# A change to a kernel

A Trainium2 kernel in raw Bass. Each change is traced through the code before it is run; then its result is given, and at the end why.

## The inputs

From the reference program:

~~~python
kernel_name = 'mk_vit_tower_cls_d2_tok_img768_r4_c0331a'
~~~

The reference program's inputs, by name, type and shape:

~~~text
x: float32 [4, 3, 64, 64]
cls_tok: float32 [1, 1, 192]
L0_tok_W0: float32 [64, 48]
L0_tok_b0: float32 [64]
L0_tok_W1: float32 [64, 192]
L0_tok_b1: float32 [64]
L0_tok_W2: float32 [64, 768]
L0_tok_b2: float32 [64]
L0_tok_Wf: float32 [192, 192]
L0_tok_bf: float32 [192]
L0_tok_idx0: int32 [4096]
L0_tok_idx1: int32 [1024]
L0_tok_idx2: int32 [256]
L0_attn_sc_token: float32 [1, 196, 192]
L0_attn_W_qkv: float32 [192, 576]
L0_attn_W_proj: float32 [192, 192]
L0_attn_b_proj: float32 [192]
L0_ffn_phi: float32 [192, 32, 32]
L0_ffn_scale: float32 [1]
L0_ffn_w1: float32 [32, 192, 768]
L0_ffn_b1: float32 [32, 768]
L0_ffn_w2: float32 [32, 768, 192]
L0_ffn_b2: float32 [32, 192]
L1_attn_w_in: float32 [576, 192]
L1_attn_b_in: float32 [576]
L1_attn_w_sf: float32 [576, 3]
L1_attn_b_sf: float32 [576]
L1_attn_h: float32 [48, 512]
L1_attn_norm_w: float32 [192]
L1_attn_w_out: float32 [192, 192]
L1_attn_b_out: float32 [192]
L1_ffn_router_w: float32 [192, 8]
L1_ffn_wi: float32 [8, 192, 768]
L1_ffn_wo: float32 [8, 768, 192]
~~~

## The kernel

This version passes the check below. Parts that the changes do not touch are left out, as marked.

~~~python
from contextlib import ExitStack
import concourse.bass as bass
from concourse import mybir
STAGES = 5
P = 128
B = 4
D = 192
DC = 2
DK = D // DC
NP_ = 256
JT = NP_ // P
TAIL = B * JT
NT = TAIL + 1
L = NP_ + 1
QUAD = 32
# ... lines 16 to 21 left out
AXX = mybir.AxisListType.X
ds = bass.ds
def bc(ap, axis, n):
    v = ap.unsqueeze(axis)
    return v.broadcast_to([*v.shape[:axis], n, *v.shape[axis + 1:]])
# ... lines 27 to 30 left out
        self.ps = ctx.enter_context(nc.psum_tensor("banks", [P, 8, 512], F32))
        self.ident = self.sb("ident", [P, P])
        self.h = self.sb("h", [P, NT, D])
        self.xn = self.sb("xn", [P, NT, D])
        self.xt = self.sb("xt", [DK, DC, NT * P])
# ... lines 36 to 40 left out
        self.ones = self.sb("ones", [P, P])
        self.s_half, self.s_ones = self.sem("half_ready"), self.sem("ones_ready")
        self.preload = []
        self.s_ident = self.sem("ident_loaded")
    def sb(self, name, shape, dt=F32, ctx=None):
        return (ctx or self.ctx).enter_context(self.nc.sbuf_tensor(name, shape, dt))
    def sem(self, name):
        s = self.nc.alloc_semaphore(name=name)
        if self.in_stage:
            self.stage_sems.append(s)
        return s
class Norm:
# ... lines 53 to 59 left out
        self.turned = k.sem(f"{tag}_norm_turned")
        self.xt_ready = k.sem(f"{tag}_norm_xt_ready")
# ... lines 62 to 78 left out
    def tensor(self, pe, src_ready=None):
        k = self.k
        src_ready = src_ready or self.normed
        for t in range(NT):
            pe.wait_ge(src_ready, t + 1)
            for c in range(DC):
                at = (t % 2) * 2 * P + c * P
# ... lines 86 to 88 left out
    def scalar(self, act):
        k = self.k
        for g in range((NT + 1) // 2):
            n = min(2, NT - 2 * g)
            act.wait_ge(self.turned, 2 * g + n)
            act.activation(
                k.xt[:, :, 2 * g * P:(2 * g + n) * P].rearrange("p c (t q) -> p t c q", t=n),
                k.ps[0:DK, g, 0:2 * n * P].rearrange("p (t c q) -> p t c q", t=n, c=DC),
                ACT.Copy).then_inc(self.xt_ready, 1)
NORM_BANKS = (NT + 1) // 2
# ... lines 99 to 102 left out
def stage_tok(k, a):
    nc, ps = k.nc, k.ps
    with ExitStack() as st:
        def sb(name, shape, dt=F32):
            return k.sb(name, shape, dt, st)
# ... lines 108 to 133 left out
        cls_in = k.sem("tok_cls_loaded")
# ... lines 135 to 144 left out
        with nc.Block() as block:
            @block.sync
            def _(sp):
# ... lines 148 to 150 left out
                sp.dma_start(k.ident[:, :], a["ident"]).then_inc(k.s_ident, 16)
# ... lines 152 to 161 left out
                for b in range(B):
                    sp.dma_start(k.h[QUAD * b:QUAD * b + 1, TAIL, :], a["cls"]).then_inc(cls_in, 16)
                for dst, src, loaded in k.preload:
                    sp.dma_start(dst, src).then_inc(loaded, 16)
                sp.wait_ge(cls_in, 16 * B)
            @block.gpsimd
            def _(pool):
                pool.memset(k.h[:, TAIL, :], 0.0).then_inc(cls_zero, 1)
                pool.memset(k.half[:, :], -0.5).then_inc(k.s_half, 1)
                pool.memset(k.ones[:, :], 1.0).then_inc(k.s_ones, 1)
# ... lines 172 to 185 left out
            def _(pe):
# ... lines 187 to 206 left out
                for b in range(B):
                    mm = pe.transpose(ps[0:96, 5, b * P:(b + 1) * P],
                                      g1b[:, b, :], k.ident[:, :])
# ... lines 210 to 220 left out
                for i in range(2):
                    pe.wait_ge(by0, i + 1)
                    for b in range(B):
                        mm = pe.transpose(ps[0:48, i, b * P:(b + 1) * P],
                                          g0b[:, i, b, :], k.ident[:, :])
# ... lines 226 to 232 left out
                for t in range(TAIL):
                    b, j = t // JT, t % JT
# ... lines 235 to 241 left out
            def _(act):
                for i in range(2):
                    act.wait_ge(tr2, i + 1)
                    act.activation(x2t[:, i, :, :].rearrange("p b q -> p (b q)"), ps[0:48, i, :],
                                   ACT.Copy).then_inc(xt2, 1)
                act.wait_ge(zm2, 1)
                for i in range(2):
                    act.activation(z2[:, 2 * i:2 * i + 2, :].rearrange("p b d -> p (b d)"),
                                   ps[0:16, 3 + i, 0:2 * D], ACT.Copy).then_inc(zr2, 1)
                act.wait_ge(zm1, 1)
                for i in range(2):
                    act.activation(z1[0:64, 2 * i:2 * i + 2, :].rearrange("p b d -> p (b d)"),
                                   ps[0:64, 6 + i, 0:2 * D], ACT.Copy).then_inc(zr1, 1)
                act.wait_ge(ym0, 2)
                act.activation(y0t[:, 512:1024], ps[0:E_TOK, 5, :], ACT.Identity,
                               bias=tb[:, 0:1]).then_inc(yr0[1], 1)
            @block.vector
            def _(dve):
                dve.wait_ge(ym2, 1)
                dve.tensor_scalar(y2t[:, :], ps[0:E_TOK, 2, 0:64], tb[:, 2:3], None,
                                  ALU.add).then_inc(yr2, 1)
# ... lines 263 to 269 left out
                dve.tensor_scalar(y1t[:, :], ps[0:E_TOK, 2, 256:512], tb[:, 1:2], None,
                                  ALU.add).then_inc(yr1, 1)
                for i in range(2):
                    dve.wait_ge(got0[i], 256)
                    dve.tensor_copy(g0b[:, i, :, :].rearrange("p b (g c) -> p b g c", c=3),
                                    g0[:, i, :, :].rearrange("p g (b c) -> p b g c", b=B)
                                    ).then_inc(by0, 1)
                for i in range(2):
                    dve.wait_ge(tr0, i + 1)
                    dve.tensor_copy(
                        x0t[:, :].rearrange("p (b j q) -> p b j q", b=B, j=2)[:, :, i, :],
                        ps[0:48, i, :].rearrange("p (b q) -> p b q", b=B)).then_inc(xt0, 1)
                dve.wait_ge(ym0, 1)
                dve.tensor_scalar(y0t[:, 0:512], ps[0:E_TOK, 2, :], tb[:, 0:1], None,
                                  ALU.add).then_inc(yr0[0], 1)
                for b in range(B):
                    dve.wait_ge(hm, JT * (b + 1))
                    dve.tensor_copy(k.h[:, JT * b:JT * b + JT, :].rearrange("p t d -> p (t d)"),
                                    ps[:, (3, 4, 6, 7)[b], 0:JT * D]).then_inc(hr, 1)
def store(k, out):
    stored = k.sem("out_stored")
    with k.nc.Block() as block:
        @block.sync
        def _(sp):
            for b in range(B):
                sp.dma_start(out[b, 1:L, :].rearrange("(j p) d -> p j d", p=P),
                             k.h[:, JT * b:JT * (b + 1), :]).then_inc(stored, 16)
                sp.dma_start(out[b, 0:1, :], k.h[QUAD * b:QUAD * b + 1, TAIL, :]).then_inc(stored, 16)
            sp.wait_ge(stored, 16 * 2 * B)
# ... lines 299 to 536 stand in the diff
    def rows(w):
        return w.reshape(DC, DK, -1).transpose(1, 0, 2)
    def quarters(w):
        o = np.zeros((D, HEADS, QUAD), w.dtype)
# ... lines 541 to 555 stand in the diff
ES = EX * SL
HID = 768
HJ = HID // P
R = P // SL
EC = EX // R
L2_TINY = 1e-24
def alloc_soft(k, a, st):
    k.w1 = [k.sb(f"soft_w1_{r}", [DK, DC, HID], F32, st) for r in range(R)]
    k.w2 = [k.sb(f"soft_w2_{r}", [P, HJ, D], F32, st) for r in range(R)]
    k.b1 = k.sb("soft_b1", [P, EX, HJ], F32, st)
    k.b2 = k.sb("soft_b2", [EX, D], F32, st)
    k.scale = k.sb("soft_scale", [DK, 1], F32, st)
    k.s_w = [k.sem(f"soft_w_loaded{r}") for r in range(R)]
    k.s_soft = k.sem("soft_small_loaded")
    k.preload += [(k.b1[:, :, :], a["sb1"], k.s_soft), (k.b2[:, :], a["sb2"], k.s_soft),
                  (k.scale[:, :], a["sscale"].broadcast_to([DK, 1]), k.s_soft)]
    for r in range(R):
        k.preload += [(k.w1[r][:, :, :], a["sw1"][r], k.s_w[r]), (k.w2[r][:, :, :], a["sw2"][r], k.s_w[r])]
def stage_soft(k, a):
    nc, ps = k.nc, k.ps
    with ExitStack() as st:
        slots = k.sb("slots", [DK, DC, EX, B * SL], F32, st)
        cwt = k.sb("combine_t", [P, EC, NT * P], F32, st)
        cst = k.sb("expert_share_t", [EX, NT * P], F32, st)
        soft_dispatch(k, a, slots, cwt, cst)
        soft_experts(k, a, slots, cwt, cst)
def soft_dispatch(k, a, slots, cwt, cst):
    nc, ps = k.nc, k.ps
    ORDER = [TAIL, *range(TAIL)]
    with ExitStack() as st:
        def sb(name, shape, dt=F32):
            return k.sb(name, shape, dt, st)
# ... lines 588 to 609 left out
        norm = Norm(k, "soft")
# ... lines 611 to 615 left out
        logit, me_r, ngm_r, sub, exped, f0_r = (
            k.sem(f"soft_{n}") for n in ("logits", "expert_max", "max", "shifted", "exp", "max_factor"))
        se_r, fs_r, zi_r, f_r, cs_r, dw_r, cw_r, g_r = (
            k.sem(f"soft_{n}") for n in ("sums", "weighted_sums", "zinv", "f", "share", "dw", "cw", "g"))
# ... lines 620 to 622 left out
        with nc.Block() as block:
# ... lines 624 to 627 left out
            def _(pool):
                pool.memset(half[:, :], -0.5).then_inc(half_r, 1)
                norm.gpsimd(pool)
# ... lines 631 to 635 left out
                for n, t in enumerate(ORDER):
# ... lines 637 to 641 left out
                    pool.tensor_tensor(cw[:, n % 2, :].rearrange("p (e s) -> p e s", e=EX),
                                       ex[:, n % 2, :].rearrange("p (e s) -> p e s", e=EX),
                                       bc(f[:, t, :], 2, SL), ALU.mult).then_inc(cw_r, 1)
            @block.tensor
            def _(pe):
                pe.wait_ge(sq_r, 2)
                for c in range(2):
                    for d in range(DC):
                        mm = pe.matmul(ps[0:DK, 5 + c, :], k.ones[0:DK, 0:DK],
# ... lines 651 to 654 left out
                pe.wait_ge(norm.xt_ready, NORM_BANKS)
# ... lines 656 to 664 left out
                def turn(n):
                    pe.wait_ge(cw_r, n + 1)
                    if n >= 1:
                        pe.wait_ge(cwt_r, 2 * n)
                    for e in range(EC):
                        mm = pe.transpose(ps[:, 4 + e // 4, (e % 4) * P:(e % 4 + 1) * P],
                                          cw[:, n % 2, e * P:(e + 1) * P], k.ident[:, :])
                    mm.then_inc(cw_t, 1)
                def slot_inputs(b):
                    pe.wait_ge(dw_r, 2 * b + 3)
                    for q in range(4):
# ... lines 676 to 684 left out
                        row = slice(QUAD * b, QUAD * b + 1)
# ... lines 686 to 701 left out
            def _(act):
# ... lines 703 to 705 left out
                for t in range(NT):
                    act.wait_ge(norm.normed, t + 1)
                    act.activation(dw[:, 0, 0:D], k.xn[:, t, :], ACT.Square,
                                   accum_out=ss[:, t:t + 1]).then_inc(ss_r, 1)
                    act.wait_ge(ss_r, t + 1)
                norm.scalar(act)
                for n in range(NT):
                    t = ORDER[n]
                    act.wait_ge(sub, n + 1)
                    act.activation(ex[:, n % 2, :], ex[:, n % 2, :], ACT.Exp).then_inc(exped, 1)
                    act.wait_ge(ngm_r, n + 1)
                    act.activation(f0[:, t, :], me[:, t, :], ACT.Exp,
                                   bias=ngm[:, t:t + 1]).then_inc(f0_r, 1)
                    act.wait_ge(cw_t, n + 1)
                    for c in range(2):
                        act.activation(cwt[:, 4 * c:4 * c + 4, t * P:(t + 1) * P],
                                       ps[:, 4 + c, :].rearrange("p (e q) -> p e q", e=4),
                                       ACT.Copy).then_inc(cwt_r, 1)
# ... lines 724 to 737 left out
            def _(dve):
# ... lines 739 to 754 left out
                def shift(n):
# ... lines 756 to 766 left out
                    dve.tensor_reduce(ngm[:, t:t + 1], me[:, t, :], AXX, ALU.max,
                                      negate=True).then_inc(ngm_r, 1)
# ... lines 769 to 794 left out
def soft_experts(k, a, slots, cwt, cst):
    nc, ps = k.nc, k.ps
    with ExitStack() as st:
# ... lines 798 to 803 left out
        with nc.Block() as block:
# ... lines 805 to 812 left out
            def _(pe):
# ... lines 814 to 847 left out
                for b in range(B):
                    at = TAIL * P + QUAD * b
# ... lines 850 to 854 left out
            def _(act):
                with act.Fori(0, EC) as i:
                    for r in range(R):
                        for j in range(HJ):
                            if j % 3 == 0:
                                act.wait_ge(l1, (i * R + r) * 2 + j // 3 + 1)
                            ins = act.activation(
                                hid[:, r % 2, j, :],
                                ps[:, 2 * (r % 2) + j // 3, (j % 3) * P:(j % 3 + 1) * P], ACT.Gelu,
                                bias=k.b1[:, ds(i * R + r, 1), j])
# ... lines 865 to 867 left out
            def _(dve):
# ... lines 869 to 876 left out
                for g in range(TAIL // 2):
                    dve.wait_ge(comb, 2 * g + 2)
                    hh = k.h[:, 2 * g:2 * g + 2, :].rearrange("p t d -> p (t d)")
                    dve.tensor_tensor(hh, hh, ps[:, g, 0:2 * D], ALU.add).then_inc(added, 1)
                for b in range(B):
                    dve.wait_ge(comb_c, b + 1)
                    hh = k.h[QUAD * b:QUAD * b + 1, TAIL, :]
# ... lines 884 to 909 left out
def hyena_inputs(k, a, xs):
    nc, ps = k.nc, k.ps
    with ExitStack() as st:
        def sb(name, shape, dt=F32):
            return k.sb(name, shape, dt, st)
# ... lines 915 to 923 left out
        norm = Norm(k, "hy")
# ... lines 925 to 928 left out
        with nc.Block() as block:
# ... lines 930 to 943 left out
            def _(pe):
                norm.tensor(pe)
                pe.wait_ge(w_in, 80)
                for b in range(B):
                    if b == 3:
                        pe.wait_ge(norm.xt_ready, NORM_BANKS)
                    for j in range(JT):
                        for d in range(DC):
                            at = (j * DC + d) * P
# ... lines 953 to 971 left out
                def turn(q):
                    pe.wait_ge(c2, q + 1)
                    if q >= 1:
                        pe.wait_ge(xr, 3 * q)
                    main, cls = (1, 0) if q < 2 else (0, NP_)
                    for j in range(JT):
                        for b in range(B):
                            mm = pe.transpose(ps[:, 6 + j, b * DK:(b + 1) * DK],
                                              uc[:, q % 2, b, main + j * P:main + (j + 1) * P],
                                              k.ident[0:DK, 0:DK])
                    for b in range(B):
                        mm = pe.matmul(ps[0:1, 3 * (q % 2) + 2, P + b * DK:P + (b + 1) * DK],
                                       uc[:, q % 2, b, cls:cls + 1], k.ident[0:DK, 0:DK], start=True, stop=True)
                    mm.then_inc(tm, 1)
# ... lines 986 to 992 left out
            def _(act):
# ... lines 994 to 1001 left out
                def bias(q):
                    u, main, cls = (uf, 3, 2) if q < 2 else (ub, 0, NP_)
# ... lines 1004 to 1030 left out
            def _(dve):
# ... lines 1032 to 1034 left out
                for q in range(UC):
# ... lines 1036 to 1039 left out
                    u, at = (uf, (0, 1, 2)) if q < 2 else (ub, (2, 1, 0))
# ... lines 1041 to 1048 left out
def hyena_mix(k, a, xs):
    nc, ps = k.nc, k.ps
    (x0, x0c), (x1, x1c), (xv, xvc) = xs
    GN = HG * B
    with ExitStack() as st:
        def sb(name, shape, dt=F32):
            return k.sb(name, shape, dt, st)
# ... lines 1056 to 1073 left out
        ms_r, mse_r, rms_r, yn_r, yn_t, yt_r, proj, h1, h2 = (
# ... lines 1075 to 1077 left out
        with nc.Block() as block:
# ... lines 1079 to 1114 left out
            def _(pe):
# ... lines 1116 to 1138 left out
                for t in range(NT):
                    pe.wait_ge(yn_r, t + 1)
                    for d in range(DC):
                        at = (t % 2) * 2 * P + d * P
# ... lines 1143 to 1238 left out
    nc, ps = k.nc, k.ps
    with ExitStack() as st:
        def sb(name, shape, dt=F32):
            return k.sb(name, shape, dt, st)
        rw = sb("router_w", [DK, DC, SE])
        tri = sb("before", [P, P])
# ... lines 1245 to 1250 left out
        zeros = sb("zeros", [P, D])
# ... lines 1252 to 1276 left out
        norm = Norm(k, "switch")
        c_in, zero, cleared = (k.sem(f"switch_{n}") for n in ("consts_loaded", "zeros_ready", "scratch_clear"))
# ... lines 1279 to 1591 left out
~~~

## The check

Each version is built for the chip and then run in the instruction-level simulator with its race detector on. The run must end, and the outputs must be finite and agree with the reference within bounds. A version can fail by a data race, a semaphore race, a deadlock, NaN or inf, wrong values, a read of memory that it has not written, or a refusal by the build. The simulator fills memory that was never written with NaN and refuses most reads of bytes that still belong to an earlier tile.

## Change 1, to the kernel above

~~~diff
--- before.py
+++ after.py
@@ -299,238 +299,380 @@
 HEADS = 12
 DH = D // HEADS
 HC = 3
+HG4 = 4
 SC = 196
 NK = L + SC
-KT = 4
-KR = -(-NK // KT)
-NKP = KT * KR
-STEPS = HEADS * JT + 1
+VW = QUAD
+K_TILES = ((0, P), (P, P), (2 * P, 99), (2 * P + 98, 99))
+V_ROWS = (P, P, 98, 99)
+CHUNKS = B * HC
+N_ATTN_W = 8 + B
 def alloc_attn(k, a, st):
     k.wq = k.sb("wq", [DK, DC, HC * P], F32, st)
     k.wk = k.sb("wk", [DK, DC, HC * P], F32, st)
     k.wv = k.sb("wv", [DK, DC, D], F32, st)
-    k.wp = k.sb("wp", [DK, DC, D], F32, st)
-    k.bp = k.sb("bp", [1, D], F32, st)
-    k.head_of_row = k.sb("head_of_row", [P, HC, HEADS], F32, st)
-    k.head_dims = k.sb("head_dims", [HEADS, D], F32, st)
-    k.xb = k.sb("xb", [DK, DC, NKP], F32, st)
+    k.wp = k.sb("wp", [P, HC, D], F32, st)
+    k.head_mask = k.sb("head_mask", [P, HC, QUAD], F32, st)
+    k.sum_of_row = k.sb("sum_of_row", [P, P], F32, st)
+    k.one_row = k.sb("one_row", [P, 1], F32, st)
+    k.sct = k.sb("sct", [DK, DC, SC], F32, st)
+    k.x2 = k.sb("x2", [DK, DC, B, 98], F32, st)
     k.s_attn_w = k.sem("attn_weights_loaded")
     k.preload += [(dst, a[n], k.s_attn_w) for dst, n in (
         (k.wq[:, :, :], "wq"), (k.wk[:, :, :], "wk"), (k.wv[:, :, :], "wv"), (k.wp[:, :, :], "wp"),
-        (k.bp[:, :], "bp"), (k.head_of_row[:, :, :], "head_of_row"),
-        (k.head_dims[:, :], "head_dims"), (k.xb[:, :, L:NKP], "sct"))]
+        (k.head_mask[:, :, :], "head_mask"), (k.sum_of_row[:, :], "sum_of_row"),
+        (k.one_row[:, :], "one_row"), (k.sct[:, :, :], "sct"))]
+    for b in range(B):
+        k.preload += [(k.x2[:, :, b, 1:98], a["sct"][:, :, 0:97], k.s_attn_w)]
 def stage_attn(k, a):
     nc, ps = k.nc, k.ps
     with ExitStack() as st:
         def sb(name, shape, dt=F32):
             return k.sb(name, shape, dt, st)
-        qt = sb("qt", [P, HC, L])
-        kt = sb("kt", [P, HC, NKP])
-        vt = sb("vt", [KR, KT, D])
-        qc = sb("qc", [P, HC, HEADS])
-        prob = sb("prob", [P, 3, NKP])
-        pt = sb("pt", [KR, 3, KT * P])
-        nmax = sb("nmax", [P, STEPS])
-        rsum = sb("rsum", [P, STEPS])
-        rinv = sb("rinv", [P, STEPS])
-        on = sb("on", [P, JT, D])
-        oc = sb("oc", [HEADS, D])
-        ot = sb("ot", [DK, JT, DC, P])
-        otc = sb("otc", [DK, DC, P])
+        xq = sb("xq", [DK, DC, B, L])
+        qt = sb("qt", [P, HC, B, L])
+        kt = sb("kt", [P, HC, B, NK])
+        vt = sb("vt", [P, 3 * B + 1, HEADS * VW])
+        qc = sb("qc", [P, HC, B, QUAD])
+        nmc = sb("nmc", [P, 1])
+        pcr = sb("pcr", [P, NK])
+        pct = sb("pct", [P, 4, P])
+        nm = sb("nm", [P, 2, JT, P])
+        qa = sb("qa", [P, 2, NP_])
+        pt = sb("pt", [P, 4, 2, 2, L])
+        oc = sb("oc", [P, 2, L])
+        rinv = sb("rinv", [P, 2, JT, HG4])
+        rwide = sb("rwide", [P, 2, JT, P])
+        ot = sb("ot", [P, 2, HC, NP_])
+        clso = sb("clso", [P, B, HC])
+        rcls = sb("rcls", [P, CHUNKS])
+        otc = sb("otc", [P, HC, P])
         norm = Norm(k, "attn")
-        xb_r = k.sem("attn_xb_ready")
-        zero = k.sem("attn_pads_zero")
-        q_m, k_m, v_m = (k.sem(f"attn_{n}_product") for n in "qkv")
-        q_r, k_r, v_r = (k.sem(f"attn_{n}_ready") for n in "qkv")
-        qc_r = k.sem("attn_cls_q_ready")
-        score, negmax, exped = (k.sem(f"attn_{n}") for n in ("scores", "negmax", "exp"))
-        turned, pt_r, pv = (k.sem(f"attn_{n}") for n in ("probs_turned", "pt_ready", "pv"))
-        rinv_r, on_r, on_t, ot_r = (k.sem(f"attn_{n}") for n in ("rinv", "out_scaled", "out_turned", "ot"))
-        otc_m, otc_r, proj, h_r = (k.sem(f"attn_{n}") for n in ("cls_turned", "cls_ot", "proj", "h_added"))
-        proj_c = k.sem("attn_cls_proj")
-        LAG = 2
+        zero, ones_r = k.sem("attn_pads_zero"), k.sem("attn_v_ones")
+        xq_r, x2_r = k.sem("attn_xq_ready"), k.sem("attn_x2_ready")
+        ksc_m, v3_m, ksc_r, v3_r = (k.sem(f"attn_{n}") for n in ("ksc", "v3", "ksc_ready", "v3_ready"))
+        q_m, k_m, v_m, v2_m = (k.sem(f"attn_{n}_product") for n in ("q", "k", "v", "v2"))
+        q_r, k_r, v_r, v2_r = (k.sem(f"attn_{n}_ready") for n in ("q", "k", "v", "v2"))
+        qc_r, sc_m, nmc_r, pcr_r, pct_m, pct_r = (
+            k.sem(f"attn_cls_{n}") for n in ("q", "scores", "negmax", "exp", "turned", "pt"))
+        score, maxed, mrow, qa_r = (k.sem(f"attn_{n}") for n in ("scores", "negmax", "max_rows", "q_less_max"))
+        scored_t, exped, cls_in, pv = (k.sem(f"attn_{n}") for n in ("scores_t", "exp", "cls_columns", "pv"))
+        oc_r, clso_r, sums_t, rinv_r, rwide_r, rinv_b, ot_r = (
+            k.sem(f"attn_{n}") for n in ("out_copied", "cls_out", "sums_turned", "rinv", "rinv_wide",
+                                         "rinv_spread", "ot"))
+        proj, h_r = k.sem("attn_proj"), k.sem("attn_h_added")
+        csum, rcls_r, otc_r, proj_c = (k.sem(f"attn_cls_{n}") for n in ("sums", "rinv", "ot", "proj"))
         with nc.Block() as block:
             @block.gpsimd
             def _(pool):
-                pool.memset(prob[:, :, NK:NKP], 0.0).then_inc(zero, 1)
+                pool.memset(vt[:, :, :], 0.0).then_inc(zero, 1)
+                pool.memset(nm[:, :, :, :], 0.0).then_inc(zero, 1)
                 pool.memset(otc[:, :, :], 0.0).then_inc(zero, 1)
+                pool.wait_ge(zero, 3)
+                pool.memset(vt[:, :, DH:HEADS * VW:VW], 1.0).then_inc(ones_r, 1)
                 norm.gpsimd(pool)
+                def widen(n):
+                    pool.wait_ge(rinv_r, n + 1)
+                    pool.tensor_copy(rwide[:, n % 2, :, :].rearrange("p j (g q) -> p j g q", g=HG4),
+                                     bc(rinv[:, n % 2, :, :], 3, QUAD)).then_inc(rwide_r, 1)
+                for n in range(CHUNKS):
+                    b, c = n // HC, n % HC
+                    for i in range(4):
+                        g, t = i // 2 * 2, i % 2 * 2
+                        s, kr = 4 * n + i, P if i % 2 == 0 else 99
+                        if s == 0:
+                            pool.wait_ge(pct_r, 2)
+                        if s >= 4:
+                            pool.wait_ge(pv, s - 3)
+                        at = QUAD * b + 4 * c + g
+                        pool.tensor_copy(pt[0:kr, s % 4, :, :, NP_],
+                                         pct[0:kr, t:t + 2, at:at + 2].rearrange("p t g -> p g t")
+                                         ).then_inc(cls_in, 1)
+                        if i == 0 and n >= 1:
+                            widen(n - 1)
+                    pool.wait_ge(oc_r, n + 1)
+                    pool.tensor_copy(clso[:, b, c:c + 1], oc[:, n % 2, NP_:L]).then_inc(clso_r, 1)
+                widen(CHUNKS - 1)
             @block.tensor
             def _(pe):
+                pe.wait_ge(k.s_attn_w, 16 * N_ATTN_W)
+                for c in range(HC):
+                    for d in range(DC):
+                        mm = pe.matmul(ps[:, 5 + c, 0:SC], k.wk[:, d, c * P:(c + 1) * P], k.sct[:, d, :],
+                                       start=d == 0, stop=d == DC - 1)
+                    mm.then_inc(ksc_m, 1)
+                for d in range(DC):
+                    mm = pe.matmul(ps[0:99, 5, 256:256 + D], k.sct[:, d, 97:SC], k.wv[:, d, :],
+                                   start=d == 0, stop=d == DC - 1)
+                mm.then_inc(v3_m, 1)
                 norm.tensor(pe)
-                pe.wait_ge(k.s_attn_w, 16 * 8)
-                pe.wait_ge(k.s_ones, 1)
-                pe.wait_ge(zero, 2)
-                pe.wait_ge(norm.xt_ready, NORM_BANKS)
-                with pe.Fori(0, B) as i:
-                    pe.wait_ge(xb_r, i * 2 + 2)
+                for b in range(B):
+                    if b == 0:
+                        pe.wait_ge(xq_r, NORM_BANKS)
+                        pe.wait_ge(x2_r, 1)
+                        pe.wait_ge(ksc_r, HC)
+                        pe.wait_ge(v3_r, 1)
                     for c in range(HC):
+                        if b > 0:
+                            pe.wait_ge(q_r, (b - 1) * HC + c + 1)
                         for d in range(DC):
-                            mm = pe.matmul(ps[:, c, 0:L], k.wq[:, d, c * P:(c + 1) * P],
-                                           k.xb[:, d, 0:L], start=d == 0, stop=d == DC - 1)
+                            mm = pe.matmul(ps[:, c, 0:L], k.wq[:, d, c * P:(c + 1) * P], xq[:, d, b, :],
+                                           start=d == 0, stop=d == DC - 1)
                         mm.then_inc(q_m, 1)
                     for c in range(HC):
+                        if b > 0:
+                            pe.wait_ge(k_r, (b - 1) * HC + c + 1)
                         for d in range(DC):
-                            mm = pe.matmul(ps[:, 3 + c, 0:NKP], k.wk[:, d, c * P:(c + 1) * P],
-                                           k.xb[:, d, :], start=d == 0, stop=d == DC - 1)
+                            mm = pe.matmul(ps[:, 3 + c, 0:L], k.wk[:, d, c * P:(c + 1) * P], xq[:, d, b, :],
+                                           start=d == 0, stop=d == DC - 1)
                         mm.then_inc(k_m, 1)
-                    for t in range(KT):
+                    if b > 0:
+                        pe.wait_ge(v_r, b)
+                    for t in range(JT):
                         for d in range(DC):
-                            mm = pe.matmul(ps[0:KR, 6 + t // 2, (t % 2) * D:(t % 2 + 1) * D],
-                                           k.xb[:, d, t * KR:(t + 1) * KR], k.wv[:, d, :],
-                                           start=d == 0, stop=d == DC - 1)
-                        mm.then_inc(v_m, 1)
-                    def scores(s):
-                        h, j = s // JT, s % JT
-                        c, g = h // 4, h % 4
-                        if s < 3:
-                            pe.wait_ge(q_r, i * HC + HC)
-                            pe.wait_ge(k_r, i * HC + HC)
-                        else:
-                            pe.wait_ge(exped, i * STEPS + s - 2)
-                        if s < STEPS - 1:
-                            row = slice(QUAD * g, QUAD * g + DH)
-                            pe.matmul(ps[:, s % 3, 0:NK], qt[row, c, j * P:(j + 1) * P],
-                                      kt[row, c, 0:NK], start=True, stop=True).then_inc(score, 1)
-                        else:
-                            pe.wait_ge(qc_r, i + 1)
-                            for c in range(HC):
-                                mm = pe.matmul(ps[0:HEADS, s % 3, 0:NK], qc[:, c, :], kt[:, c, 0:NK],
-                                               start=c == 0, stop=c == HC - 1)
-                            mm.then_inc(score, 1)
-                    def turn(s):
-                        pe.wait_ge(exped, i * STEPS + s + 1)
-                        if s >= 3:
-                            pe.wait_ge(pt_r, i * STEPS + s - 2)
-                        for t in range(KT):
-                            mm = pe.transpose(ps[0:KR, 3 + s % 3, t * P:(t + 1) * P],
-                                              prob[:, s % 3, t * KR:(t + 1) * KR], k.ident[:, :])
-                        mm.then_inc(turned, 1)
-                    def values(s):
-                        pe.wait_ge(pt_r, i * STEPS + s + 1)
-                        if s == 0:
-                            pe.wait_ge(v_r, i * 2 + 2)
-                        h, j = s // JT, s % JT
-                        for t in range(KT):
-                            if s < STEPS - 1:
-                                mm = pe.matmul(ps[:, 6 + j, h * DH:(h + 1) * DH],
-                                               pt[:, s % 3, t * P:(t + 1) * P],
-                                               vt[:, t, h * DH:(h + 1) * DH],
-                                               start=t == 0, stop=t == KT - 1)
-                            else:
-                                mm = pe.matmul(ps[0:HEADS, 6, 256:256 + D],
-                                               pt[:, s % 3, t * P:t * P + HEADS], vt[:, t, :],
-                                               start=t == 0, stop=t == KT - 1)
-                        mm.then_inc(pv, 1)
-                    for s in range(STEPS + LAG + 1):
-                        if s < STEPS:
-                            scores(s)
-                        if 0 <= s - LAG < STEPS:
-                            turn(s - LAG)
-                        if s - LAG - 1 >= 0:
-                            values(s - LAG - 1)
-                    pe.wait_ge(on_r, i * 3 + 3)
+                            mm = pe.matmul(ps[:, 6, t * D:(t + 1) * D], xq[:, d, b, t * P:(t + 1) * P],
+                                           k.wv[:, d, :], start=d == 0, stop=d == DC - 1)
+                    mm.then_inc(v_m, 1)
+                    if b > 0:
+                        pe.wait_ge(v2_r, b)
                     for d in range(DC):
-                        mm = pe.matmul(ps[0:DK, 4, d:d + 1], oc[:, d * DK:(d + 1) * DK],
-                                       k.ones[0:HEADS, 0:1], start=True, stop=True)
-                    mm.then_inc(otc_m, 1)
+                        mm = pe.matmul(ps[0:98, 7, 0:D], k.x2[:, d, b, :], k.wv[:, d, :],
+                                       start=d == 0, stop=d == DC - 1)
+                    mm.then_inc(v2_m, 1)
+                pe.wait_ge(q_r, HC * B)
+                pe.wait_ge(k_r, HC * B)
+                pe.wait_ge(v_r, B)
+                pe.wait_ge(v2_r, B)
+                pe.wait_ge(zero, 3)
+                pe.wait_ge(ones_r, 1)
+                def scores(n, i):
+                    b, c, j = n // HC, n % HC, i // 2
+                    if 4 * n + i >= 1:
+                        pe.wait_ge(maxed, 4 * n + i)
+                    for q in range(2):
+                        g = i % 2 * 2 + q
+                        row = slice(QUAD * g, QUAD * g + DH)
+                        mm = pe.matmul(ps[:, q, 0:NK], qt[row, c, b, j * P:(j + 1) * P], kt[row, c, b, :],
+                                       start=True, stop=True)
+                    mm.then_inc(score, 1)
+                def max_rows(n):
+                    pe.wait_ge(maxed, 4 * n + 4)
+                    if n >= 2:
+                        pe.wait_ge(ot_r, n - 1)
+                    if n >= 4 and n % HC == 1:
+                        pe.wait_ge(h_r, n // HC)
                     for j in range(JT):
-                        for d in range(DC):
-                            at = (j * DC + d) * P
-                            mm = pe.transpose(ps[0:DK, 3, at:at + P], on[:, j, d * DK:(d + 1) * DK],
-                                              k.ident[:, :])
-                    mm.then_inc(on_t, 1)
-                    pe.wait_ge(ot_r, i + 1)
+                        mm = pe.matmul(ps[:, 7, j * P:(j + 1) * P], nm[:, n % 2, j, :], k.ident[:, :],
+                                       start=True, stop=True)
+                    mm.then_inc(mrow, 1)
+                def scores_t(n, i):
+                    b, c, s = n // HC, n % HC, 4 * n + i
+                    if i == 0:
+                        pe.wait_ge(qa_r, n + 1)
+                    if s >= 2:
+                        pe.wait_ge(exped, s - 1)
+                    for u in range(2):
+                        at, kr = K_TILES[i % 2 * 2 + u]
+                        for q in range(2):
+                            g = i // 2 * 2 + q
+                            row = slice(QUAD * g, QUAD * g + DH + 1)
+                            mm = pe.matmul(ps[0:kr, 2 + s % 2 * 2 + q, u * NP_:(u + 1) * NP_],
+                                           kt[row, c, b, at:at + kr], qa[row, n % 2, :], start=True, stop=True)
+                    mm.then_inc(scored_t, 1)
+                def values(n, i):
+                    b, c, s = n // HC, n % HC, 4 * n + i
+                    pe.wait_ge(exped, s + 1)
+                    pe.wait_ge(cls_in, s + 1)
+                    if i == 0 and n >= 1:
+                        pe.wait_ge(oc_r, n)
+                    for u in range(2):
+                        t = i % 2 * 2 + u
+                        tile, vr = 3 * b + t if t < 3 else 3 * B, V_ROWS[t]
+                        for q in range(2):
+                            g = i // 2 * 2 + q
+                            at = (4 * c + g) * VW
+                            mm = pe.matmul(ps[QUAD * g:QUAD * (g + 1), 6, 0:L], vt[0:vr, tile, at:at + VW],
+                                           pt[0:vr, s % 4, q, u, :], start=t == 0, stop=t == 3)
+                    mm.then_inc(pv, 1)
+                def turn_sums(n):
+                    pe.wait_ge(oc_r, n + 1)
+                    pe.wait_ge(qa_r, min(n + 2, CHUNKS))
+                    if n % HC == 0 and n >= HC:
+                        pe.wait_ge(h_r, n // HC)
                     for j in range(JT):
-                        out = ps[:, 5, j * D:(j + 1) * D]
-                        for d in range(DC):
-                            pe.matmul(out, ot[:, j, d, :], k.wp[:, d, :], start=d == 0, stop=False)
-                        mm = pe.matmul(out, k.ones[0:1, :], k.bp[:, :], start=False, stop=True)
+                        mm = pe.transpose(ps[:, 7, j * P:(j + 1) * P], oc[:, n % 2, j * P:(j + 1) * P],
+                                          k.ident[:, :])
+                    mm.then_inc(sums_t, 1)
+                def spread(n):
+                    pe.wait_ge(rwide_r, n + 1)
+                    for j in range(JT):
+                        mm = pe.matmul(ps[:, 7, NP_ + j * P:NP_ + (j + 1) * P], rwide[:, n % 2, j, :],
+                                       k.ident[:, :], start=True, stop=True)
+                    mm.then_inc(rinv_b, 1)
+                def project(b):
+                    pe.wait_ge(ot_r, HC * (b + 1))
+                    for j in range(JT):
+                        for c in range(HC):
+                            mm = pe.matmul(ps[:, 7, j * D:(j + 1) * D], ot[:, b % 2, c, j * P:(j + 1) * P],
+                                           k.wp[:, c, :], start=c == 0, stop=c == HC - 1)
                     mm.then_inc(proj, 1)
-                pe.wait_ge(otc_r, B)
-                out = ps[:, 4, 0:D]
-                for d in range(DC):
-                    pe.matmul(out, otc[:, d, :], k.wp[:, d, :], start=d == 0, stop=False)
-                pe.matmul(out, k.ones[0:1, :], k.bp[:, :], start=False, stop=True).then_inc(proj_c, 1)
+                pe.wait_ge(qc_r, 1)
+                for c in range(HC):
+                    for b in range(B):
+                        mm = pe.matmul(ps[QUAD * b:QUAD * (b + 1), 6, 0:NK], qc[:, c, b, :], kt[:, c, b, :],
+                                       start=c == 0, stop=c == HC - 1)
+                mm.then_inc(sc_m, 1)
+                for i in range(4):
+                    scores(0, i)
+                pe.wait_ge(pcr_r, 1)
+                for t in range(4):
+                    at, kr = K_TILES[t]
+                    mm = pe.transpose(ps[0:kr, 7, t * P:(t + 1) * P], pcr[:, at:at + kr], k.ident[:, :])
+                mm.then_inc(pct_m, 1)
+                pe.wait_ge(pct_r, 2)
+                max_rows(0)
+                for n in range(CHUNKS + 1):
+                    for i in range(4):
+                        if n + 1 < CHUNKS:
+                            scores(n + 1, i)
+                        if n < CHUNKS:
+                            scores_t(n, i)
+                        if i == 0 and n >= 1:
+                            turn_sums(n - 1)
+                        if i >= 1 and n < CHUNKS:
+                            values(n, i - 1)
+                        if i == 2 and n >= 1:
+                            spread(n - 1)
+                        if i == 3 and n >= 1 and n % HC == 0:
+                            project(n // HC - 1)
+                    if n + 1 < CHUNKS:
+                        max_rows(n + 1)
+                    if n < CHUNKS:
+                        values(n, 3)
+                pe.wait_ge(clso_r, CHUNKS)
+                pe.matmul(ps[:, 6, 0:CHUNKS], k.sum_of_row[:, :], clso[:, :, :].rearrange("p b c -> p (b c)"),
+                          start=True, stop=True).then_inc(csum, 1)
+                pe.wait_ge(otc_r, 1)
+                for c in range(HC):
+                    mm = pe.matmul(ps[:, 5, 0:D], otc[:, c, :], k.wp[:, c, :], start=c == 0, stop=c == HC - 1)
+                mm.then_inc(proj_c, 1)
             @block.scalar
             def _(act):
-                norm.scalar(act)
-                with act.Fori(0, B) as i:
+                act.wait_ge(k.s_attn_w, 16 * N_ATTN_W)
+                for c in range(HC):
+                    act.wait_ge(ksc_m, c + 1)
+                    act.activation(kt[:, c, :, L:NK], bc(ps[:, 5 + c, 0:SC], 1, B), ACT.Identity,
+                                   bias=k.one_row[:, 0:1]).then_inc(ksc_r, 1)
+                act.wait_ge(v3_m, 1)
+                act.wait_ge(ones_r, 1)
+                act.activation(vt[0:99, 3 * B, :].rearrange("p (h v) -> p h v", v=VW)[:, :, 0:DH],
+                               ps[0:99, 5, 256:256 + D].rearrange("p (h v) -> p h v", v=DH),
+                               ACT.Copy).then_inc(v3_r, 1)
+                for g in range(B):
+                    act.wait_ge(norm.turned, 2 * g + 2)
+                    act.activation(xq[:, :, g, 0:NP_].rearrange("p c (t q) -> p t c q", t=JT),
+                                   ps[0:DK, g, :].rearrange("p (t c q) -> p t c q", t=JT, c=DC),
+                                   ACT.Copy).then_inc(xq_r, 1)
+                act.wait_ge(norm.turned, NT)
+                cls = ps[0:DK, B, 0:2 * P].rearrange("p (c q) -> p c q", c=DC)[:, :, 0:P:QUAD]
+                act.activation(xq[:, :, :, NP_], cls, ACT.Copy).then_inc(xq_r, 1)
+                act.activation(k.x2[:, :, :, 0], cls, ACT.Copy).then_inc(x2_r, 1)
+                for b in range(B):
                     for c in range(HC):
-                        act.wait_ge(q_m, i * HC + c + 1)
-                        act.activation(qt[:, c, :], ps[:, c, 0:L], ACT.Copy,
+                        act.wait_ge(q_m, b * HC + c + 1)
+                        act.activation(qt[:, c, b, :], ps[:, c, 0:L], ACT.Copy,
                                        scale=DH ** -0.5).then_inc(q_r, 1)
-                    for t in range(2):
-                        act.wait_ge(v_m, i * KT + 2 * t + 2)
-                        act.activation(vt[:, 2 * t:2 * t + 2, :].rearrange("p t d -> p (t d)"),
-                                       ps[0:KR, 6 + t, 0:2 * D], ACT.Copy).then_inc(v_r, 1)
-                    for s in range(STEPS):
-                        n = P if s < STEPS - 1 else HEADS
-                        act.wait_ge(negmax, i * STEPS + s + 1)
-                        if s >= 3:
-                            act.wait_ge(turned, i * STEPS + s - 2)
-                        act.activation(prob[0:n, s % 3, 0:NK], ps[0:n, s % 3, 0:NK], ACT.Exp,
-                                       bias=nmax[0:n, s:s + 1],
-                                       accum_out=rsum[0:n, s:s + 1]).then_inc(exped, 1)
-                    act.wait_ge(on_t, i + 1)
-                    act.activation(ot[:, :, :, :].rearrange("p j c q -> p (j c q)"), ps[0:DK, 3, :],
-                                   ACT.Copy).then_inc(ot_r, 1)
+                    act.wait_ge(v_m, b + 1)
+                    act.activation(
+                        vt[:, 3 * b:3 * b + 2, :].rearrange("p t (h v) -> p t h v", v=VW)[:, :, :, 0:DH],
+                        ps[:, 6, 0:JT * D].rearrange("p (t h v) -> p t h v", t=JT, v=DH),
+                        ACT.Copy).then_inc(v_r, 1)
+                act.wait_ge(nmc_r, 1)
+                act.activation(pcr[:, :], ps[:, 6, 0:NK], ACT.Exp, bias=nmc[:, 0:1]).then_inc(pcr_r, 1)
+                act.wait_ge(pct_m, 1)
+                act.activation(pct[:, 0:2, :], ps[:, 7, 0:2 * P].rearrange("p (t q) -> p t q", t=2),
+                               ACT.Copy).then_inc(pct_r, 1)
+                act.activation(pct[0:99, 2:4, :], ps[0:99, 7, 2 * P:4 * P].rearrange("p (t q) -> p t q", t=2),
+                               ACT.Copy).then_inc(pct_r, 1)
+                for n in range(CHUNKS):
+                    for i in range(4):
+                        s, kr = 4 * n + i, P if i % 2 == 0 else 99
+                        act.wait_ge(scored_t, s + 1)
+                        if s >= 4:
+                            act.wait_ge(pv, s - 3)
+                        at = 2 + s % 2 * 2
+                        act.activation(pt[0:kr, s % 4, :, :, 0:NP_],
+                                       ps[0:kr, at:at + 2, :].rearrange("p g (t q) -> p g t q", t=2),
+                                       ACT.Exp).then_inc(exped, 1)
+                    act.wait_ge(pv, 4 * n + 4)
+                    if n >= 2:
+                        act.wait_ge(ot_r, n - 1)
+                        act.wait_ge(clso_r, n - 1)
+                    act.activation(oc[:, n % 2, :], ps[:, 6, 0:L], ACT.Copy).then_inc(oc_r, 1)
             @block.vector
             def _(dve):
                 norm.vector(dve)
-                dve.wait_ge(norm.xt_ready, NORM_BANKS)
-                dve.wait_ge(k.s_attn_w, 16 * 8)
-                dve.wait_ge(zero, 2)
-                with dve.Fori(0, B) as i:
-                    dve.tensor_copy(k.xb[:, :, 0:NP_], k.xt[:, :, ds(i * NP_, NP_)]).then_inc(xb_r, 1)
-                    dve.tensor_copy(k.xb[:, :, NP_:L],
-                                    k.xt[:, :, ds(i * QUAD + TAIL * P, 1)]).then_inc(xb_r, 1)
+                dve.wait_ge(k.s_attn_w, 16 * N_ATTN_W)
+                dve.wait_ge(zero, 3)
+                dve.wait_ge(ones_r, 1)
+                for b in range(B):
                     for c in range(HC):
-                        dve.wait_ge(k_m, i * HC + c + 1)
-                        dve.tensor_copy(kt[:, c, :], ps[:, 3 + c, 0:NKP]).then_inc(k_r, 1)
-                    dve.wait_ge(q_r, i * HC + HC)
-                    dve.tensor_tensor(qc[:, :, :], qt[:, :, NP_:L].broadcast_to([P, HC, HEADS]),
-                                      k.head_of_row[:, :, :], ALU.mult).then_inc(qc_r, 1)
-                    def copy(s):
-                        n = P if s < STEPS - 1 else HEADS
-                        dve.wait_ge(turned, i * STEPS + s + 1)
-                        if s >= 3:
-                            dve.wait_ge(pv, i * STEPS + s - 2)
-                        dve.tensor_copy(
-                            pt[:, s % 3, :].rearrange("p (t q) -> p t q", t=KT)[:, :, 0:n],
-                            ps[0:KR, 3 + s % 3, :].rearrange("p (t q) -> p t q", t=KT)[:, :, 0:n]
-                        ).then_inc(pt_r, 1)
-                    for s in range(STEPS + LAG):
-                        if s < STEPS:
-                            n = P if s < STEPS - 1 else HEADS
-                            dve.wait_ge(score, i * STEPS + s + 1)
-                            dve.tensor_reduce(nmax[0:n, s:s + 1], ps[0:n, s % 3, 0:NK], AXX, ALU.max,
-                                              negate=True).then_inc(negmax, 1)
-                        if s >= LAG:
-                            copy(s - LAG)
-                    dve.wait_ge(exped, i * STEPS + STEPS)
-                    dve.reciprocal(rinv[:, 0:STEPS - 1], rsum[:, 0:STEPS - 1]).then_inc(rinv_r, 1)
-                    dve.reciprocal(rinv[0:HEADS, STEPS - 1:STEPS],
-                                   rsum[0:HEADS, STEPS - 1:STEPS]).then_inc(rinv_r, 1)
-                    dve.wait_ge(rinv_r, i * 2 + 2)
-                    dve.wait_ge(pv, i * STEPS + STEPS)
-                    for j in range(JT):
-                        dve.tensor_tensor(
-                            on[:, j, :].rearrange("p (h d) -> p h d", h=HEADS),
-                            ps[:, 6 + j, 0:D].rearrange("p (h d) -> p h d", h=HEADS),
-                            bc(rinv[:, j:STEPS - 1:JT], 2, DH), ALU.mult).then_inc(on_r, 1)
-                    dve.scalar_tensor_tensor(oc[:, :], ps[0:HEADS, 6, 256:256 + D],
-                                             rinv[0:HEADS, STEPS - 1:STEPS], k.head_dims[:, :],
-                                             ALU.mult, ALU.mult).then_inc(on_r, 1)
-                    dve.wait_ge(otc_m, i + 1)
-                    dve.tensor_copy(otc[:, :, ds(i * QUAD, 1)],
-                                    ps[0:DK, 4, 0:DC].unsqueeze(2)).then_inc(otc_r, 1)
-                    dve.wait_ge(proj, i + 1)
-                    dve.tensor_tensor(k.h[:, ds(i * JT, JT), :], k.h[:, ds(i * JT, JT), :],
-                                      ps[:, 5, 0:JT * D].rearrange("p (j d) -> p j d", j=JT),
-                                      ALU.add).then_inc(h_r, 1)
+                        dve.wait_ge(k_m, b * HC + c + 1)
+                        dve.tensor_scalar(kt[:, c, b, 0:L], ps[:, 3 + c, 0:L], k.one_row[:, 0:1], None,
+                                          ALU.add).then_inc(k_r, 1)
+                    dve.wait_ge(v2_m, b + 1)
+                    dve.tensor_copy(
+                        vt[0:98, 3 * b + 2, :].rearrange("p (h v) -> p h v", v=VW)[:, :, 0:DH],
+                        ps[0:98, 7, 0:D].rearrange("p (h v) -> p h v", v=DH)).then_inc(v2_r, 1)
+                dve.wait_ge(q_r, HC * B)
+                dve.tensor_tensor(qc[:, :, :, :], bc(k.head_mask[:, :, :], 2, B),
+                                  bc(qt[:, :, :, NP_], 3, QUAD), ALU.mult).then_inc(qc_r, 1)
+                def negmax(n, i):
+                    s, j, p = 4 * n + i, i // 2, i % 2
+                    dve.wait_ge(score, s + 1)
+                    if n >= 2:
+                        dve.wait_ge(mrow, n - 1)
+                    at = QUAD * 2 * p + DH
+                    dve.tensor_reduce(nm[:, n % 2, j, at:at + QUAD + 1:QUAD], ps[:, 0:2, 0:NK], AXX, ALU.max,
+                                      negate=True).then_inc(maxed, 1)
+                def less_max(n):
+                    dve.wait_ge(mrow, n + 1)
+                    dve.tensor_tensor(qa[:, n % 2, :], qt[:, n % HC, n // HC, 0:NP_], ps[:, 7, 0:NP_],
+                                      ALU.add).then_inc(qa_r, 1)
+                dve.wait_ge(sc_m, 1)
+                dve.tensor_reduce(nmc[:, 0:1], ps[:, 6, 0:NK], AXX, ALU.max, negate=True).then_inc(nmc_r, 1)
+                for i in range(4):
+                    negmax(0, i)
+                less_max(0)
+                for n in range(CHUNKS + 1):
+                    for i in range(4):
+                        if n + 1 < CHUNKS:
+                            negmax(n + 1, i)
+                        if i == 0 and n >= 1:
+                            m = n - 1
+                            dve.wait_ge(sums_t, m + 1)
+                            sums = ps[:, 7, 0:NP_].rearrange("p (j g q) -> p j g q", j=JT, g=HG4)[:, :, :, DH]
+                            dve.reciprocal(rinv[:, m % 2, :, :], sums).then_inc(rinv_r, 1)
+                        if i == 2 and n >= 1:
+                            m = n - 1
+                            dve.wait_ge(rinv_b, m + 1)
+                            dve.tensor_tensor(ot[:, m // HC % 2, m % HC, :], oc[:, m % 2, 0:NP_],
+                                              ps[:, 7, NP_:2 * NP_], ALU.mult).then_inc(ot_r, 1)
+                        if i == 3 and n >= 1 and n % HC == 0:
+                            b = n // HC - 1
+                            dve.wait_ge(proj, b + 1)
+                            hh = k.h[:, b * JT:(b + 1) * JT, :]
+                            dve.tensor_tensor(hh, hh, ps[:, 7, 0:JT * D].rearrange("p (j d) -> p j d", j=JT),
+                                              ALU.add).then_inc(h_r, 1)
+                    if n + 1 < CHUNKS:
+                        less_max(n + 1)
+                dve.wait_ge(csum, 1)
+                dve.reciprocal(rcls[:, :], ps[:, 6, 0:CHUNKS]).then_inc(rcls_r, 1)
+                dve.wait_ge(rcls_r, 1)
+                dve.tensor_tensor(otc[:, :, 0:P:QUAD], clso[:, :, :].rearrange("p b c -> p c b"),
+                                  rcls[:, :].rearrange("p (b c) -> p c b", b=B), ALU.mult).then_inc(otc_r, 1)
                 dve.wait_ge(proj_c, 1)
-                dve.tensor_tensor(k.h[:, TAIL, :], k.h[:, TAIL, :], ps[:, 4, 0:D],
+                dve.tensor_tensor(k.h[:, TAIL, :], k.h[:, TAIL, :], ps[:, 5, 0:D],
                                   ALU.add).then_inc(h_r, 1)
 def layout_attn(i):
     import numpy as np
@@ -541,15 +683,20 @@
         o[:, :, :DH] = w.reshape(D, HEADS, DH)
         return rows(o.reshape(D, HC * P))
     w = i["L0_attn_W_qkv"]
-    sct = np.zeros((D, NKP - L), np.float32)
-    sct[:, :SC] = i["L0_attn_sc_token"][0].T
-    head = np.zeros((P, HC, HEADS), np.float32)
+    wp = np.zeros((HC, HG4, QUAD, D), np.float32)
+    wp[:, :, :DH] = i["L0_attn_W_proj"].reshape(HC, HG4, DH, D)
+    wp[0, 0, DH] = i["L0_attn_b_proj"]
+    mask = np.zeros((P, HC, QUAD), np.float32)
     for h in range(HEADS):
-        head[QUAD * (h % 4):QUAD * (h % 4) + DH, h // 4, h] = 1
+        mask[QUAD * (h % 4):QUAD * (h % 4) + DH, h // 4, h] = 1
+    row = np.arange(P)
+    sums = (row[:, None] == row[None, :] // QUAD * QUAD + DH).astype(np.float32)
     return {
         "wq": quarters(w[:, 0:D]), "wk": quarters(w[:, D:2 * D]), "wv": rows(w[:, 2 * D:]),
-        "wp": rows(i["L0_attn_W_proj"]), "bp": i["L0_attn_b_proj"].reshape(1, D), "sct": rows(sct),
-        "head_of_row": head, "head_dims": np.repeat(np.eye(HEADS, dtype=np.float32), DH, axis=1),
+        "wp": wp.reshape(HC, P, D).transpose(1, 0, 2),
+        "sct": rows(np.ascontiguousarray(i["L0_attn_sc_token"][0].T)),
+        "head_mask": mask, "sum_of_row": sums,
+        "one_row": (row % QUAD == DH).astype(np.float32).reshape(P, 1),
     }
 EX = 32
 SL = 32
~~~

### Trace

1. Hunks.
- Constants: HG4=4, VW=32, K_TILES (0,128),(128,128),(256,99),(354,99), V_ROWS (128,128,98,99), CHUNKS=12, N_ATTN_W=12; NK=453.
- alloc_attn: wp [128,3,192], head_mask, sum_of_row, one_row, sct [96,2,196], x2 [96,2,4,98]; 8+4 preload DMAs on s_attn_w.
- stage_attn: new tiles xq, qt, kt, vt [128,13,384], nm, qa, pt [128,4,2,2,257], oc, rinv, rwide, ot, clso; new semaphores.
- gpsimd: memsets of vt, nm, otc, ones column; CLS columns into pt; widen; clso.
- tensor: banks 5-7 (sc keys, v3), 0-7 (q, k, v), then scores 0-1, scores_t 2-5, values 6, and bank 7 shared by max_rows, turn_sums, spread, project.
- scalar: `norm.scalar` removed; copies, Exp, oc.
- vector: kt, vt, qc, negmax, less_max, rinv, ot, h.
- layout_attn: bias in wp row 16, masks.

2. Preload count: 8+4 DMAs give 192, equal to `16 * N_ATTN_W`; all three engines wait for the full value.

3. Prologue banks. PE writes banks 5, 6, 7 (ksc 1-3), then v3 into `ps[0:99, 5, 256:448]` with no wait. ACT waits `ksc_m, 1` and reads `ps[:, 5, 0:196]`. Does anything keep that read apart from the v3 write? The v3 matmuls increment `v3_m`, which ACT awaits only after all three copies. PE awaits `ksc_r` only at b==0, after v3 and `norm.tensor`. So the ACT read of bank 5, partitions 0-127, and the PE write of bank 5, partitions 0-98, are unordered. The Trainium skill, PSUM — Partial Sum Buffer, states that two engines on one bank and quadrant collide even on disjoint columns. In time, ACT starts after matmul 2; v3 is matmuls 7-8. The ACT copy moves 4x196=784 elements per partition, roughly 0.9 µs, and four fp32 matmuls of 196 columns lie between. Overlap is plausible, and the order is missing on every schedule. This is a bank conflict with disjoint bytes.

4. Norm banks 0-4. With `norm.scalar` gone, its `xt_ready` increments go too. The printed lines of `Norm.tensor` wait only on `src_ready`; lines 86-88 are left out. ACT reads bank g after `turned` 2g+2, when both tiles of that bank are done. PE overwrites banks 0-3 after `xq_r` 5 and bank 4 after `x2_r` 1 as well; `ksc_r` 3 and `v3_r` 1 free banks 5-7. Ordered.

5. Projections. For b=1, c=0 PE waits `q_r` 1 before rewriting bank 0; `k_r`, `v_r`, `v2_r` guard banks 3-5, 6, 7 in the same way. vt writes by ACT follow `ones_r` (awaited before v3), and DVE awaits it too. x2 column 0 comes from ACT, columns 1:98 from DMA. Keys 256..353 use V tile 2 (98 rows), keys 354..452 use sct 97:196 (99 rows). Key 354 appears in two K tiles, and V_ROWS 98 drops the duplicate.

6. scores/negmax. scores(n,i) waits `maxed` 4n+i, so banks 0-1 are free. negmax writes nm columns 16,48 (p=0) and 80,112 (p=1; stop 113). The nm slot is reused after `mrow` n-1. The other columns were zeroed under `zero` 3. Closed by those waits.

7. CLS path. Bank 6 scores, `sc_m`→nmc→`nmc_r`→pcr→`pcr_r`→transposes in bank 7→`pct_m`→two ACT copies→`pct_r` 2→max_rows(0). The accumulation groups sit in separate quadrants (b), so the interleaved starts stay independent. values(0,0) writes bank 6 after `pcr_r`. Sound.

8. Bank 7 in the main loop, n=1. Order on PE: turn_sums(0) at i=0, spread(0) at i=2, max_rows(2), all bank 7.
- turn_sums(0) waits `qa_r` 2: less_max(1) has read columns 0:256.
- spread(0) waits `rwide_r` 1, which follows `rinv_r` 1, so the reciprocal has finished reading.
- max_rows(2) waits `ot_r` 1: the read of columns 256:512 is done.
- n=3: spread(2), then project(0) waits `ot_r` 3; max_rows(4) has 4%3==1 and waits `h_r` 1.
- n=12: turn_sums(11) waits `qa_r` 12; project(3) waits `ot_r` 12.
- turn_sums(n) after spread(n-1)'s reader: `qa_r` n+2 follows `mrow` n+2, which followed `ot_r` n. For n=11, `qa_r` 12 implies `mrow` 12 from max_rows(11), which waited `ot_r` 10 only, the ot of chunk 9. The ot of chunk 10 (`ot_r` 11) reads bank 7 columns 256:512 in iteration 11, i=2. turn_sums(11) runs in iteration 12, i=0, and waits `oc_r` 12; ACT's oc(11) waited `ot_r` 10. max_rows(12) does not exist. Nothing therefore orders turn_sums(11), writing columns 0:256, after DVE's read of columns 256:512 of the same bank. A second unordered bank pair, though separated in time by values(11,2..3).

9. Deadlock? Pool in chunk n: cls_in 4n+1, then widen(n-1) waits `rinv_r` n, needing turn_sums(n-1), issued at i=0 before values(n,0). It needs `oc_r` n (`pv` 4n, issued in the previous iteration). DVE reaches the reciprocal after negmax(n+1,0), whose score is issued. Pool s≥4 waits `pv` s-3: for i=1, values(n-1,1), long done. scores(n+1,1) needs `maxed` 4n+5, given before the reciprocal. No cycle appears.

10. SBUF reuse. qa slot n%2: less_max(n+2) follows `mrow` n+3, whose matmul comes after scores_t(n) on PE; the Trainium skill, TensorE: Matmul & The Clock Gate, states that matmuls complete in program order. pt slots are guarded by `pv` s-3 on ACT and Pool. oc slot: `ot_r`, `clso_r` n-1, and turn_sums(n-2) precedes both. rinv slot: reciprocal(m+2) follows ot(m) via PE, after widen(m). The ot slot b%2 is rewritten after `rinv_b`, later than project(b-2).

11. Row tiles. scores uses q→bank q, and consecutive calls are separated by `maxed`. scores_t uses bank by q; the same bank returns at s+2 after `exped` s-1, so different row tiles never share a bank unsynchronised. Row slices start at 0, 32, 64, 96.

12. Written bytes and values. pt rows 0:99 for odd i are fully written; `pct[0:99, 2:4]` matches. Row 16 of each quadrant of kt is 1 through one_row, and qa row 16 holds -max. Sum row 16 comes from the vt ones column; normalised it is 1 and picks up the bias in wp. Rows 17-31 are zero, the sums are positive, so the reciprocals are finite. CLS columns at=32b+4c+g match head_mask. Final `ps[:, 6, 0:12]` follows `clso_r` 12; bank 5 follows `exped` 48 through values.

13. Legality and space. Pool touches only SBUF; each DVE op has one PSUM input. The widest ACT patterns have three free dims after slicing. Stage tiles total about 112 KiB per partition; the full total cannot be formed, since the expert weights' lifetime is in left-out lines.

14. Weighing. The first fault met is step 3: ACT reads bank 5 while the v3 matmuls write it, with no semaphore between, unordered on every schedule and at the start of the stage. Step 8's last-chunk pair on bank 7 comes much later. The Trainium skill does not say whether the simulator's detector tracks banks or bytes; both pairs have disjoint bytes, so a pass remains possible. The forecast is a PSUM bank conflict on bank 5.

Verdict before the run: it fails with a data race (chance of passing: 27 in 100).

### Result

The version failed with a data race.

~~~text
PsumBankConflict: PSUM bank conflict (core 0): Activation READ(banks) and the earlier PE WRITE(banks) both use PSUM bank 5, partitions 0-31, and nothing orders them: the earlier instruction is PE instruction #80 and engine Activation is only synchronized with PE instructions through #74.
Prior Instruction I-555 :  PE Matmult out=[dt.float32@banks_set+2816:[[4096, 99], [1, 192]]] in=[dt.float32@wv_set+192:[[384, 96], [1, 192]], dt.float32@sct_set+293:[[392, 96], [1, 99]]] start_tensor_calc=False stop_tensor_calc=True tile_size=(128, 128) tile_position=(0, 0)  update:S[attn_v3]++1
Current Instruction I-1574 : ACT Activation wait:S[attn_ksc]>=1 out=[dt.float32@kt_set+257:[[5436, 128], [453, 4], [1, 196]]] in=[dt.float32@banks_set+2560:[[4096, 128], [0, 4], [1, 196]], dt.float32@one_row_set:[[1, 128], [1, 1]], 1, 0] func=ActivationFunctionType.Identity  update:S[attn_ksc_ready]++1
~~~

## Trying a fix

Step 3 found it: PE #80, the last v3 matmul, writes bank 5; ACT's first key copy reads it knowing PE only through #74. PE needs `ksc_r` 1 before v3. Step 8's last pair, `turn_sums(11)` against the `ot_r` 11 read, needs a wait too.

~~~diff
--- before.py
+++ after.py
@@ -402,4 +402,5 @@
                                        start=d == 0, stop=d == DC - 1)
                     mm.then_inc(ksc_m, 1)
+                pe.wait_ge(ksc_r, 1)
                 for d in range(DC):
                     mm = pe.matmul(ps[0:99, 5, 256:256 + D], k.sct[:, d, 97:SC], k.wv[:, d, :],
@@ -498,4 +499,6 @@
                     pe.wait_ge(oc_r, n + 1)
                     pe.wait_ge(qa_r, min(n + 2, CHUNKS))
+                    if n >= 1:
+                        pe.wait_ge(ot_r, n)
                     if n % HC == 0 and n >= HC:
                         pe.wait_ge(h_r, n // HC)
~~~

The first ACT copy needs only `ksc_m` 1, so PE's wait before v3 cannot deadlock. `ot_r` n needs `spread(n - 1)`, which PE issues before `turn_sums(n)`, so that wait closes bank 7 without a cycle. No memory or increment is added. The remaining risk is a second fault hidden so far, in left-out norm lines, in the space total or in the values. Chance of passing: 77 in 100.

The patched version passed the check.

The run confirms that the patched version passes; it was not run on a chip. The patch cures both bank conflicts, though no run tested the `ot_r` wait alone, and before `turn_sums(11)` that wait adds no order. It gives up v3 overlapping the first key copy. ACT awaiting `v3_m` before that copy would also do. "needs only `ksc_m` 1" is false: ACT first awaits `s_attn_w` 192.

## Why change 1 failed

The Trainium skill, PSUM — Partial Sum Buffer, states the rule: two engines on one bank and quadrant collide even on disjoint columns, with status 1004 and wrong read data. A chip would be harmed whenever the accesses overlap in time (not run). Before the change nothing protected such a pair, because these lines are new. After the v3 product, PE returns to bank 5 only behind `ksc_r` and `v3_r`; the v3 product itself had no such wait.

The trace in hindsight. Steps 3 and 8 hold. The message settles step 14's doubt: for two engines' accesses in PSUM the detector tracks banks and quadrants, not bytes.

Step 11 is false in "returns at s+2 after `exped` s-1": step s+2 waits for `exped` s+1. Step 13's "Stage tiles total about 112 KiB" is false: they sum to 100,160 bytes, 97.8 KiB; adding the tiles of `alloc_attn` gives 113.0 KiB. Step 10's "turn_sums(n-2) precedes both" is false for `clso_r`: the clso copy of chunk n-2 waits for `oc_r` n-1, as turn_sums(n-2) does, and nothing orders the two; of these two waits only `ot_r` covers turn_sums(n-2)'s read of oc. Step 13's "each DVE op has one PSUM input" should read at most one, since the qc and otc products have none. Step 4 rested on the left-out lines of `Norm.tensor`.

Step 8's second pair holds by the code, though no run reported it: turn_sums(11) was ordered only after `ot_r` 10, while the bank-7 read increments it to 11. The patched version does not have it, since `pe.wait_ge(ot_r, n)` waits for 11.

To carry over. When a change packs a second matmul output into free columns of a PSUM bank that another engine evacuates, check that some wait orders the reader against every PE write to that bank and quadrant: the reader waits for the last write, or the later write waits for the read. In a pipelined loop, recheck the last trip wherever a `min(...)` clamps a wait value.
